# A change to a kernel

A Trainium2 kernel in raw Bass. Each change is traced through the code before it is run; then its result is given, and at the end why.

## The inputs

From the reference program:

~~~python
kernel_name = 'mk_xattn_ffn_d2_seqx_r4_d37f6e'
~~~

The reference program's inputs, by name, type and shape:

~~~text
x: float32 [8, 512, 256]
ctx_1024: float32 [8, 512, 256]
L0_xattn_ig_kernel: float32 [768, 4]
L0_xattn_ig_bias: float32 [4]
L0_xattn_fg_kernel: float32 [768, 4]
L0_xattn_fg_bias: float32 [4]
L0_xattn_outnorm_weight: float32 [4, 64]
L0_ffn_w1: float32 [256, 1024]
L0_ffn_b1: float32 [1024]
L0_ffn_w2: float32 [1024, 256]
L0_ffn_b2: float32 [256]
L1_xattn_W_Query: float32 [256, 1024]
L1_xattn_W_Key: float32 [256, 1024]
L1_xattn_W_Value: float32 [256, 1024]
L1_xattn_W_Output: float32 [1024, 256]
L1_xattn_B_Query: float32 [1024]
L1_xattn_B_Key: float32 [1024]
L1_xattn_B_Value: float32 [1024]
L1_xattn_B_Output: float32 [256]
L1_ffn_gate_w: float32 [8, 256]
L1_ffn_w1: float32 [8, 256, 256]
L1_ffn_w2: float32 [8, 256, 256]
~~~

## The kernel

This version passes the check below. Parts that the changes do not touch are left out, as marked.

~~~python
from contextlib import ExitStack
import concourse.bass as bass
from concourse import mybir
F32 = mybir.dt.float32
BF16 = mybir.dt.bfloat16
I32 = mybir.dt.int32
U32 = mybir.dt.uint32
ALU = mybir.AluOpType
ACT = mybir.ActivationFunctionType
AX = mybir.AxisListType
ds = bass.ds
P = 128
B, S, D = 8, 512, 256
# ... lines 14 to 16 left out
DC = D // P
MH, MD = 4, 64
F = 1024
FC = F // P
AH, AD = 16, 64
HP = AH // 2
E, EF = 8, 256
CAP = N // E
CT = CAP // P
# ... lines 26 to 30 left out
def sems(ctx, nc, phase, names):
    return {n: ctx.enter_context(nc.semaphore(f"{phase}_{n}")) for n in names.split()}
# ... lines 33 to 35 left out
def norm_stats_dve(dve, s, i, x_all, tmp):
    for t in range(TPB):
        ins = dve.bn_stats(tmp["stats"][:, t, :], x_all[:, ds(i * TPB + t, 1), :].rearrange("p a d -> p (a d)"))
    ins.then_inc(s["stats"], 1)
    wait_apart(dve, s["stats"], i + 1)
    for t in range(TPB):
        ins = dve.bn_aggr(tmp["mv"][:, t, :], tmp["stats"][:, t, :])
    ins.then_inc(s["mv"], 1)
    dve.wait_ge(s["mv"], i + 1)
    dve.tensor_scalar(tmp["ve"][:, :], tmp["mv"][:, :, 1], LN_EPS, None, ALU.add).then_inc(s["ve"], 1)
def norm_apply_dve(dve, s, i, x_all, tmp, wait_free):
    wait_free()
    dve.wait_ge(s["rstd"], i + 1)
    for t in range(TPB):
        ins = dve.tensor_scalar(tmp["xn"][:, t, :], x_all[:, ds(i * TPB + t, 1), :].rearrange("p a d -> p (a d)"),
                                tmp["mv"][:, t, 0:1], tmp["rstd"][:, t:t + 1], ALU.subtract, ALU.mult)
    ins.then_inc(s["xn"], 1)
# ... lines 53 to 55 left out
def norm_batch_pool(pool, s, i, tmp, minus_half):
    wait_apart(pool, s["ve"], i + 1)
    pool.tensor_tensor(tmp["rstd"][:, :], tmp["ve"][:, :], minus_half[:, 0:TPB], ALU.pow).then_inc(s["rstd"], 1)
def norm_tmp(sb, count):
    return [{"stats": sb(f"stats{n}", [P, TPB, 6], F32), "mv": sb(f"mv{n}", [P, TPB, 2], F32),
             "ve": sb(f"ve{n}", [P, TPB], F32), "rstd": sb(f"rstd{n}", [P, TPB], F32),
             "xn": sb(f"xn{n}", [P, TPB, D], F32)} for n in range(count)]
def allocator(ctx, nc, phase):
    def sb(name, shape, dt):
        return ctx.enter_context(nc.sbuf_tensor(f"{phase}_{name}", shape, dt))
    return sb
def setup(nc, c):
    with ExitStack() as ctx:
        s = sems(ctx, nc, "st", "zero cleared fill lower")
# ... lines 70 to 76 left out
                    dve.memset(c["group"][NT * g:NT * g + NT, NT * g:NT * g + NT], 1.0)
                dve.wait_ge(s["fill"], 1)
                dve.tensor_copy(c["lower_bf"][:, :], c["lower"][:, :]).then_inc(s["lower"], 1)
            @block.gpsimd
            def _(pool):
                pool.memset(c["ident"][:, :], 0.0)
                pool.memset(c["sel"][:, :, :], 0.0)
                pool.memset(c["lower"][:, :], 1.0)
                pool.memset(c["ones_row"][:, :], 1.0)
                pool.memset(c["ones_bf"][:, :], 1.0)
                pool.memset(c["minus_half"][:, :], -0.5)
                pool.memset(c["earlier"][:, :, :], 1.0).then_inc(s["zero"], 1)
                pool.wait_ge(s["zero"], 1)
                pool.affine_select(out=c["ident"][:, :], in_=c["ident"][:, :], compare_op=ALU.not_equal, fill=1.0,
                                   base=0, pattern=[[-1, P]], channel_multiplier=1)
                pool.affine_select(out=c["sel"][:, :, :], in_=c["sel"][:, :, :], compare_op=ALU.not_equal, fill=1.0,
                                   base=0, pattern=[[-1, MH], [0, P]], channel_multiplier=1)
                pool.affine_select(out=c["lower"][:, :], in_=c["lower"][:, :], compare_op=ALU.is_gt, fill=0.0,
                                   base=0, pattern=[[1, P]], channel_multiplier=-1)
                pool.affine_select(out=c["earlier"][:, :, :], in_=c["earlier"][:, :, :], compare_op=ALU.is_gt,
                                   fill=0.0, base=0, pattern=[[1, E], [-1, E]], channel_multiplier=0)
                pool.iota(c["slot"][:, :], pattern=[[1, P]], base=0, channel_multiplier=0,
                          allow_small_or_imprecise_dtypes=True)
                pool.iota(c["part"][:, :], pattern=[[0, 1]], base=0, channel_multiplier=1,
                          allow_small_or_imprecise_dtypes=True)
                pool.iota(c["tile_no"][:, :], pattern=[[1, NT]], base=0, channel_multiplier=0,
                          allow_small_or_imprecise_dtypes=True).then_inc(s["fill"], 1)
                pool.wait_ge(s["fill"], 1)
def mlstm_gates(nc, c, x, x_all, xnT_all, ctxT_all, cols, gate_rows, max_rows, ctx_in, ig_kernel, ig_bias, fg_kernel,
                fg_bias):
    R = MH * B
    GW = 36
    with ExitStack() as ctx:
        sb = allocator(ctx, nc, "mg")
        tmp = norm_tmp(sb, 2)
        ctx_s = sb("ctx", [P, 2, TPB, D], F32)
        gk_in = sb("gk_in", [P, 3 * DC, 2 * MH], F32)
        gate_w = sb("gate_w", [P, 2 * DC, GW], F32)
        gbias = sb("gbias", [GW, 1], F32)
        own = sb("own", [GW, B, S], F32)
        ig, fg, absf, efg, lfg, cums, g, gmax, logmax, floor = (
            sb(n, [R, S], F32) for n in "ig fg absf efg lfg cums g gmax logmax floor".split())
        ps = ctx.enter_context(nc.psum_tensor("mg_ps", [P, 8, 512], F32))
        XN_BANK, CTX_BANK, GATE_BANK, COL_BANK = 0, 2, 4, 6
        s = sems(ctx, nc, "mg", "x0 x1 x2 x_rest w bias wset gw ctx0 ctx1 stats mv ve rstd xn xn_turned ctx_turned xnT ctxT gates own own_stored "
                 "ig_in fg_in rows act_rows cols_ps cols max_stored")
        xv = x.rearrange("b (t p) d -> b p t d", p=P)
        cv = ctx_in.rearrange("b (t p) d -> b p t d", p=P)
        ident = c["ident"]
        BANKS_FREE = 2
        with nc.Block() as block:
            @block.sync
            def _(sp):
                def store_gates(i):
                    sp.wait_ge(s["own"], BANKS_FREE + i + 1)
                    for half in range(2):
                        sp.dma_start(gate_rows[half, ds(i, 1), :, :].rearrange("a h n -> (a h) n"),
                                     own[32 * half:32 * half + MH, ds(i, 1), :].rearrange("h a n -> h (a n)")
                                     ).then_inc(s["own_stored"], 16)
                for i in range(2):
                    sp.dma_start(x_all[:, i * TPB:(i + 1) * TPB, :], xv[i]).then_inc(s[f"x{i}"], 16)
                sp.dma_start(gk_in[:, :, 0:MH], ig_kernel.rearrange("(c p) h -> p c h", p=P)).then_inc(s["w"], 16)
                sp.dma_start(gk_in[:, :, MH:2 * MH], fg_kernel.rearrange("(c p) h -> p c h", p=P)).then_inc(s["w"], 16)
                sp.wait_ge(s["wset"], 1)
                sp.dma_start(gbias[0:MH, :], ig_bias.rearrange("(h a) -> h a", a=1)).then_inc(s["bias"], 16)
                sp.dma_start(gbias[32:32 + MH, :], fg_bias.rearrange("(h a) -> h a", a=1)).then_inc(s["bias"], 16)
                sp.dma_start(x_all[:, 2 * TPB:3 * TPB, :], xv[2]).then_inc(s["x2"], 16)
                with sp.Fori(3, B) as i:
                    sp.dma_start(x_all[:, ds(i * TPB, TPB), :], xv[ds(i, 1)].rearrange("a p t d -> p (a t) d")
                                 ).then_inc(s["x_rest"], 16)
                with sp.Fori(0, B // 2 - 1) as pair:
                    for par in range(2):
                        i = pair * 2 + par
                        store_gates(i)
                store_gates(B - 2)
                store_gates(B - 1)
                sp.wait_ge(s["own_stored"], 32 * B)
                for half, row, name in ((0, ig, "ig_in"), (1, fg, "fg_in")):
                    sp.dma_start(row[:, :], gate_rows[half].rearrange("b h n -> (b h) n")).then_inc(s[name], 16)
                sp.wait_ge(s["rows"], 5)
                sp.dma_start(max_rows.rearrange("b h n -> (b h) n"), gmax[:, :]).then_inc(s["max_stored"], 16)
                sp.wait_ge(s["max_stored"], 16)
            @block.gpsimd
            def _(pool):
                pool.memset(gbias[:, :], 0.0).then_inc(s["wset"], 1)
                with pool.Fori(0, B // 2) as pair:
                    for par in range(2):
                        norm_batch_pool(pool, s, pair * 2 + par, tmp[par], c["minus_half"])
            @block.tensor
            def _(pe):
                def turn(i, par):
                    pe.wait_ge(s["xn"], i + 1)
                    pe.wait_ge(s["xnT"], i)
                    for k in range(DC):
                        for t in range(TPB):
                            ins = pe.transpose(ps[:, XN_BANK + k, P * t:P * t + P],
                                               tmp[par]["xn"][:, t, P * k:P * k + P], ident[:, :])
                    ins.then_inc(s["xn_turned"], 1)
                    pe.wait_ge(s[f"ctx{par}"], 16 * (i // 2 + 1))
                    pe.wait_ge(s["ctxT"], i)
# ... lines 177 to 180 left out
                    ins.then_inc(s["ctx_turned"], 1)
                def gate_maps(i, par):
                    pe.wait_ge(s["xnT"], i + 1)
                    pe.wait_ge(s["ctxT"], i + 1)
                    pe.wait_ge(s["own"], i + 1)
# ... lines 186 to 189 left out
                    ins.then_inc(s["gates"], 1)
                turn(0, 0)
                pe.wait_ge(s["gw"], 5)
# ... lines 193 to 208 left out
            def _(act):
# ... lines 210 to 212 left out
                def keep_turned(i):
                    act.wait_ge(s["xn_turned"], i + 1)
                    for k in range(DC):
                        ins = act.copy(xnT_all[:, k, ds(i * S, S)], ps[:, XN_BANK + k, :])
                    ins.then_inc(s["xnT"], 1)
                    act.wait_ge(s["ctx_turned"], i + 1)
                    for k in range(DC):
                        ins = act.copy(ctxT_all[:, k, ds(i * S, S)], ps[:, CTX_BANK + k, :])
                    ins.then_inc(s["ctxT"], 1)
                def keep_gates(i, par):
                    act.wait_ge(s["gates"], i + 1)
                    act.activation(own[:, ds(i, 1), :].rearrange("h a n -> h (a n)"), ps[0:GW, GATE_BANK + par, :],
                                   ACT.Identity, bias=gbias[:, :]).then_inc(s["own"], 1)
                load_ctx(0, 0)
                load_ctx(1, 1)
                act.wait_ge(s["bias"], 32)
# ... lines 229 to 240 left out
                act.activation(lfg[:, :], efg[:, :], ACT.Ln, bias=1.0).then_inc(s["act_rows"], 1)
# ... lines 242 to 244 left out
            def _(dve):
                dve.sem_inc(s["own"], BANKS_FREE)
                dve.memset(gate_w[:, :, :], 0.0).then_inc(s["gw"], 1)
# ... lines 248 to 251 left out
                dve.wait_ge(s["gw"], 1)
                dve.wait_ge(s["w"], 16 * 2)
                for half in range(2):
                    src = gk_in[:, :, MH * half:MH * half + MH]
                    dst = gate_w[:, :, 32 * half:32 * half + MH]
                    dve.tensor_copy(dst[:, 0:DC, :], src[:, 0:DC, :]).then_inc(s["gw"], 1)
                    dve.tensor_tensor(dst[:, DC:2 * DC, :], src[:, DC:2 * DC, :], src[:, 2 * DC:3 * DC, :],
                                      ALU.add).then_inc(s["gw"], 1)
                dve.wait_ge(s["x2"], 16)
                dve.wait_ge(s["xn"], 1)
                norm_stats_dve(dve, s, 2, x_all, tmp[0])
                norm_apply_dve(dve, s, 1, x_all, tmp[1], lambda: None)
                dve.wait_ge(s["x_rest"], 16 * (B - 3))
                def stats_ahead(i, par):
                    wait_apart(dve, s["xn"], i)
                    norm_stats_dve(dve, s, i + 1, x_all, tmp[1 - par])
                    norm_apply_dve(dve, s, i, x_all, tmp[par], lambda: dve.wait_ge(s["xn_turned"], i - 1))
# ... lines 269 to 272 left out
                norm_apply_dve(dve, s, B - 1, x_all, tmp[1], lambda: dve.wait_ge(s["xn_turned"], B - 2))
# ... lines 274 to 339 left out
def mlstm_mix(nc, c, s_fin, m, x_all, xnT_all, ctxT_all, max_rows, ctx_in, outnorm):
# ... lines 341 to 346 left out
    with ExitStack() as ctx:
# ... lines 348 to 355 left out
        hT = sb("hT", [MD + 1, 2, S], F32)
        ps = ctx.enter_context(nc.psum_tensor("mm_ps", [P, 8, 512], F32))
        M_BANK, C_BANK, H_BANK, TURN_BANK = 0, 2, 5, 7
        s = sems(ctx, nc, "mm", "ones kh kl k2 qh ql mrow vaug m_ps d_exp d_masked c_ps c pv hT h_turned")
# ... lines 360 to 378 left out
        with nc.Block() as block:
            @block.sync
            def _(sp):
                def load(i, par):
# ... lines 383 to 389 left out
                    for h in range(MH):
                        own = slice(MD * (h % 2), MD * (h % 2) + MD)
                        for half in range(2):
                            sp.dma_start(k2[MD * half:MD * half + MD, par, h, :, :].bitcast(F32),
                                         k_own[own, :, h // 2, :].bitcast(F32)).then_inc(s["k2"], 16)
# ... lines 395 to 405 left out
            def _(pe):
# ... lines 407 to 411 left out
                def turn_head(u, i, par, h):
                    wait_count(pe, s_fin["hs"], u)
                    wait_apart(pe, s["hT"], u + 1)
                    for t in range(TPB):
                        ins = pe.transpose(ps[:, TURN_BANK, (MD + 1) * t:(MD + 1) * (t + 1)],
                                           hT[:, h % 2, P * t:P * t + P], c["ident"][0:MD + 1, 0:MD + 1])
# ... lines 418 to 431 left out
                def values(u, i, par, h):
                    pe.wait_ge(s["vaug"], 16 * TPB * (i + 1))
                    wait_count(pe, s["hT"], u - 1)
# ... lines 435 to 449 left out
            def _(act):
# ... lines 451 to 454 left out
                def split_queries(u, i, par, h):
                    wait_count(act, s["c_ps"], u * 3 - 3)
                    own = slice(MD * (h % 2), MD * (h % 2) + MD)
                    act.copy(q2[own, h % 2, :], xnT_all[own, h // 2, ds(i * S, S)]).then_inc(s["qh"], 1)
                def decay(u, i, par, h):
                    act.wait_ge(s["m_ps"], u + 1)
                    wait_count(act, s["c"], u * 3 - 3)
                    for t in range(TPB):
                        ins = act.activation(Dm[:, h % 2, OFF[t]:OFF[t] + LEN[t]], ps[:, M_BANK + h % 2, P * t:S],
                                             ACT.Exp, scale=-1.0, bias=m["cols"][:, 0, t, ds(u, 1)])
                    ins.then_inc(s["d_exp"], 1)
                def keep_outputs(u, i, par, h):
                    act.wait_ge(s["pv"], u + 1)
                    wait_count(act, s["h_turned"], u - 1)
                    act.copy(hT[:, h % 2, :], ps[0:MD + 1, H_BANK + h % 2, :]).then_inc(s["hT"], 1)
# ... lines 470 to 501 left out
            def _(dve):
# ... lines 503 to 515 left out
                def split_queries(u, i, par, h):
                    dve.wait_ge(s["qh"], u + 1)
                    own, other = slice(MD * (h % 2), MD * (h % 2) + MD), slice(MD - MD * (h % 2), 2 * MD - MD * (h % 2))
                    dve.tensor_tensor(q2[other, h % 2, :], xnT_all[own, h // 2, ds(i * S, S)], q2[own, h % 2, :],
# ... lines 520 to 536 left out
def mlp(nc, c, s_fin, m, x_all, xnT_all, w1, b1, w2, b2, bias_after):
    with ExitStack() as ctx:
        sb = allocator(ctx, nc, "mlp")
        tmp_in, tmp_out = norm_tmp(sb, 2)
        w1_s = sb("w1", [P, DC, F], F32)
# ... lines 542 to 544 left out
        after_s = sb("after", [P, D], F32)
        hT = sb("hT", [P, FC, S], F32)
# ... lines 547 to 549 left out
        s = sems(ctx, nc, "mlp", "w h_ps hT y_ps y b after")
        s_in = sems(ctx, nc, "mli", "stats mv ve rstd xn turned out")
        s_out = sems(ctx, nc, "mlo", "stats mv ve rstd xn turned out")
        FREE_AT_START = [s["y"], s["y_ps"], s_in["turned"], s_out["turned"], s_out["out"]]
# ... lines 554 to 558 left out
        with nc.Block() as block:
            @block.sync
            def _(sp):
                sp.dma_start(w1_s[:, :, :], w1.rearrange("(c p) f -> p c f", p=P)).then_inc(s["w"], 16)
# ... lines 563 to 580 left out
            def _(pe):
                def turn(sn, i, tmp):
                    pe.wait_ge(sn["xn"], i + 1)
                    for k in range(DC):
                        for t in range(TPB):
                            ins = pe.transpose(ps[:, TURN_BANK + k, P * t:P * t + P], tmp["xn"][:, t, P * k:P * k + P],
                                               c["ident"][:, :])
                    ins.then_inc(sn["turned"], 1)
                def step(i, first=False, last=False):
                    pe.wait_ge(s_in["out"], i + 1)
                    for f in range(FC):
                        if f >= 4:
                            pe.wait_ge(s["hT"], FC * i + f - 3)
# ... lines 594 to 596 left out
                        ins.then_inc(s["h_ps"], 1)
# ... lines 598 to 601 left out
                    pe.wait_ge(s["hT"], FC * i + FC)
                    for t in range(TPB):
                        for f in range(FC):
                            ins = pe.matmul(ps[:, Y_BANK + t // 2, D * (t % 2):D * (t % 2) + D],
                                            hT[:, f, P * t:P * t + P], w2_s[:, f, :], start=f == 0, stop=f == FC - 1)
                        if t % 2:
                            ins.then_inc(s["y_ps"], 1)
# ... lines 609 to 618 left out
            def _(act):
# ... lines 620 to 624 left out
                def step(i, first=False, last=False):
                    act.wait_ge(s["y_ps"], YB * i + 1)
                    for f in range(FC):
                        act.wait_ge(s["h_ps"], FC * i + f + 1)
                        act.activation(hT[:, f, :], ps[:, H_BANK + f % 4, :], ACT.Gelu, bias=b1_s[:, f:f + 1]
                                       ).then_inc(s["hT"], 1)
# ... lines 631 to 639 left out
            def _(dve):
# ... lines 641 to 644 left out
                def step(i, first=False, last=False):
# ... lines 646 to 650 left out
                    for bank in range(YB):
                        dve.wait_ge(s["y_ps"], YB * i + bank + 2)
# ... lines 653 to 656 left out
                        xv = x_all[:, ds(i * TPB + t, 1), :].rearrange("p a d -> p (a d)")
                        ins = dve.tensor_tensor(xv, xv, b2_s[:, :], ALU.add)
                    ins.then_inc(s["b"], 1)
                    wait_apart(dve, s["b"], i + 1)
                    norm(s_out, i, tmp_out)
                    dve.wait_ge(s_out["xn"], i + 1)
                    for t in range(TPB):
                        xv = x_all[:, ds(i * TPB + t, 1), :].rearrange("p a d -> p (a d)")
                        ins = dve.tensor_tensor(xv, xv, after_s[:, :], ALU.add)
                    ins.then_inc(s["after"], 1)
                    if first:
                        dve.wait_ge(s_fin["out"], B)
                norm(s_in, 0, tmp_in)
                dve.wait_ge(s["w"], 80)
                every_row(dve, step)
def attention(nc, c, x_all, xnT_all, ctxT_all, Wq, Wk, Wv, Wo, Bq, Bk, Bv):
    U = HP * B
    NBL = 2 * TPB
    F32R = mybir.dt.float32r
    with ExitStack() as ctx:
        sb = allocator(ctx, nc, "at")
        w_next = sb("w_next", [P, 3, DC, P], F32)
        b_next = sb("b_next", [P, 3], F32)
        w_s = sb("w", [P, 3, DC, P], F32)
        b_s = sb("b", [P, 3], F32)
        wo_s = sb("wo", [P, HP, D], F32)
        q2 = sb("q2", [P, 2, 2, S], F32R)
        k_own = sb("k_own", [P, 2, S], F32R)
        k2 = sb("k2", [P, 2, 2, 2, S], F32R)
        vT = sb("vT", [P, S], F32)
        V = sb("V", [P, 2, TPB, P], F32)
        Pr = sb("Pr", [P, 4, S], F32)
        PT = sb("PT", [P, 2, 2, TPB, S], F32)
        oT = sb("oT", [P, S], F32)
        nmax = sb("nmax", [P, 4], F32)
        rsum = sb("rsum", [P, 4], F32)
        rinv = sb("rinv", [P, 4], F32)
        ps = ctx.enter_context(nc.psum_tensor("at_ps", [P, 8, 512], F32))
        S_BANK, T_BANK, A_BANK, O_BANK, Y_BANK = 0, 2, 4, 6, 7
        s = sems(ctx, nc, "at", "w wo scaled q_ps qh ql k_ps kh kl k2 v_ps vT vturned V s_ps nmax exp rinv pn t_ps "
                 "pt_v pt_a pv oT y_ps x")
        w_dram = [W.rearrange("(c p) n -> p c n", p=P) for W in (Wq, Wk, Wv)]
        b_dram = [b.rearrange("(a p) -> p a", p=P) for b in (Bq, Bk, Bv)]
        wo_dram = Wo.rearrange("(a p) d -> p a d", p=P)
        LOADS = 6
        ON_ACT = (4, 5)
        BY_ACT = [sum(j in ON_ACT for j in range(n)) for n in range(NBL + 1)]
        BY_DVE = [n - BY_ACT[n] for n in range(NBL + 1)]
        def every_unit(eng, body, begin_pair=None):
            body(0, 0, first=True)
            with eng.Fori(0, HP - 1) as hp:
                if begin_pair:
                    begin_pair(hp)
                with eng.Fori(0, B // 2 - 2) as pair:
                    body(hp * B + pair * 2 + 1, 1)
                    body(hp * B + pair * 2 + 2, 0)
                body(hp * B + (B - 3), 1)
                body(hp * B + (B - 2), 0, switch=hp)
                body(hp * B + (B - 1), 1)
                body(hp * B + B, 0)
            with eng.Fori(0, B // 2 - 1) as pair:
                body(pair * 2 + (U - B + 1), 1)
                body(pair * 2 + (U - B + 2), 0)
            body(U - 1, 1, last=True)
            body(U, 0, drain=True)
        def wait_turned_copies(eng, u, n):
            eng.wait_ge(s["pt_v"], u * BY_DVE[NBL] + BY_DVE[n])
            if BY_ACT[n]:
                eng.wait_ge(s["pt_a"], u * BY_ACT[NBL] + BY_ACT[n])
        with nc.Block() as block:
            @block.sync
            def _(sp):
                def load_qkv(hp):
                    for k in range(3):
                        sp.dma_start(w_next[:, k, :, :], w_dram[k][:, :, ds(hp * P, P)]).then_inc(s["w"], 16)
                        sp.dma_start(b_next[:, k:k + 1], b_dram[k][:, ds(hp, 1)], allow_slow_non_contiguous=True
                                     ).then_inc(s["w"], 16)
                def double_keys(u, par):
                    sp.wait_ge(s["kh"], u + 1)
                    sp.wait_ge(s["kl"], u + 1)
                    for h in range(2):
                        for half in range(2):
                            sp.dma_start(k2[AD * half:AD * half + AD, par, h, :, :].bitcast(F32),
                                         k_own[AD * h:AD * h + AD, :, :].bitcast(F32)).then_inc(s["k2"], 16)
                load_qkv(0)
                sp.dma_start(wo_s[:, :, :], wo_dram).then_inc(s["wo"], 16)
                double_keys(0, 0)
                def body(u, par, first=False, last=False, switch=None, drain=False):
                    if drain or last:
                        return
                    double_keys(u + 1, 1 - par)
# ... lines 748 to 752 left out
            def _(pe):
# ... lines 754 to 804 left out
                def output(u, half):
# ... lines 806 to 811 left out
                    ins.then_inc(s["y_ps"], 1)
# ... lines 813 to 833 left out
            def _(act):
                def queries(u, par):
                    act.wait_ge(s["q_ps"], u + 1)
                    for h in range(2):
                        own = slice(AD * h, AD * h + AD)
                        ins = act.activation(q2[own, par, h, :], ps[own, A_BANK, :], ACT.Identity, bias=b_s[own, 0:1])
                    ins.then_inc(s["qh"], 1)
                def keys(u):
# ... lines 842 to 844 left out
                    act.activation(k_own[:, 0, :], ps[:, A_BANK + 1, :], ACT.Identity, bias=b_s[:, 1:2]
                                   ).then_inc(s["kh"], 1)
                def values(u):
                    act.wait_ge(s["v_ps"], u + 1)
                    act.wait_ge(s["vturned"], u)
                    act.activation(vT[:, :], ps[:, A_BANK, :], ACT.Identity, bias=b_s[:, 2:3]).then_inc(s["vT"], 1)
                def body(u, par, first=False, last=False, switch=None, drain=False):
                    ahead = not last and not drain
                    for j in range(NBL):
# ... lines 854 to 856 left out
                        if not drain:
# ... lines 858 to 860 left out
                            act.activation(Pr[:, j % 4, :], ps[:, S_BANK + j % 2, :], ACT.Exp,
                                           bias=nmax[:, j % 4:j % 4 + 1], accum_out=rsum[:, j % 4:j % 4 + 1]
# ... lines 863 to 869 left out
                        if not drain and j - 2 in ON_ACT:
# ... lines 871 to 891 left out
            def _(dve):
                def queries(u, par):
                    dve.wait_ge(s["qh"], u + 1)
                    for h in range(2):
                        own, other = slice(AD * h, AD * h + AD), slice(AD - AD * h, 2 * AD - AD * h)
                        ins = dve.scalar_tensor_tensor(out=q2[other, par, h, :], in0=ps[own, A_BANK, :],
                                                       scalar=b_s[own, 0:1], in1=q2[own, par, h, :], op0=ALU.add,
# ... lines 899 to 915 left out
                def keep(u, par, j):
                    if j in ON_ACT:
# ... lines 918 to 922 left out
                def add_out(u, half):
                    dve.wait_ge(s["y_ps"], 2 * u + half + 1)
# ... lines 925 to 964 left out
def logits(nc, c, landed, x_all, gate_w, rows, lg, out):
    with ExitStack() as ctx:
        sb = allocator(ctx, nc, "lo")
        tmp = norm_tmp(sb, 2)
        gw = sb("gw", [E, D], F32)
        gT = sb("gT", [P, DC, E], F32)
        xT = sb("xT", [P, 2, DC, S], F32)
        ps = ctx.enter_context(nc.psum_tensor("lo_ps", [P, 8, 512], F32))
        TURN_BANK, L_BANK, G_BANK = 0, 4, 6
        s = sems(ctx, nc, "lo", "gw gT_ps gT stats mv ve rstd xn turned xT l_ps lg stored0 stored1")
# ... lines 975 to 982 left out
        with nc.Block() as block:
            @block.sync
            def _(sp):
                rv = rows.rearrange("(b t p) d -> b p t d", p=P, t=TPB)
                def step(i, par):
                    sp.wait_ge(s["xn"], i + 1)
                    sp.dma_start(rv[ds(i, 1), :, :, 0:D].rearrange("a p t d -> p (a t) d"),
                                 tmp[par]["xn"][:, :, :]).then_inc(s[f"stored{par}"], 16)
                sp.dma_start(gw[:, :], gate_w).then_inc(s["gw"], 16)
                every_row(step)(sp)
                sp.dma_start(out[0:N, :].rearrange("(t p) d -> p t d", p=P), x_all[:, :, :]).then_inc(landed, 16)
                sp.dma_start(out[N:N + SPARE, :], c["zeros"][:, :]).then_inc(landed, 16)
# ... lines 995 to 1000 left out
            def _(dve):
                def step(i, par):
# ... lines 1003 to 1006 left out
                    if not (isinstance(i, int) and i == B - 1):
                        if not (isinstance(i, int) and i == 0):
                            wait_apart(dve, s["xn"], i)
# ... lines 1010 to 1023 left out
            def _(pe):
                def turn(i, par):
                    pe.wait_ge(s["xn"], i + 1)
                    for k in range(DC):
                        for t in range(TPB):
                            ins = pe.transpose(ps[:, TURN_BANK + DC * par + k, P * t:P * t + P],
                                               tmp[par]["xn"][:, t, P * k:P * k + P], c["ident"][:, :])
                    ins.then_inc(s["turned"], 1)
                def map_gates(i, par):
                    pe.wait_ge(s["xT"], i + 1)
                    if not (isinstance(i, int) and i < 2):
                        pe.wait_ge(s["lg"], i - 1)
                    for t in range(TPB):
                        for k in range(DC):
                            ins = pe.matmul(ps[:, L_BANK + par, E * t:E * t + E], xT[:, par, k, P * t:P * t + P],
                                            gT[:, k, :], start=k == 0, stop=k == DC - 1)
                    ins.then_inc(s["l_ps"], 1)
                pe.wait_ge(s["gw"], 16)
                for k in range(DC):
                    ins = pe.transpose(ps[:, G_BANK, E * k:E * k + E], gw[:, P * k:P * k + P], c["ident"][0:E, 0:E])
# ... lines 1044 to 1059 left out
            def _(act):
                def keep_turned(i, par):
                    act.wait_ge(s["turned"], i + 1)
                    for k in range(DC):
                        ins = act.copy(xT[:, par, k, :], ps[:, TURN_BANK + DC * par + k, :])
                    ins.then_inc(s["xT"], 1)
# ... lines 1066 to 1078 left out
def router(nc, c, lg, rows, prob, final, chunk, slot):
    with ExitStack() as ctx:
# ... lines 1081 to 1083 left out
        before = sb("before", [P, NT, E], F32)
# ... lines 1085 to 1105 left out
        s = sems(ctx, nc, "ro", "stored v key key_ps count found T_ps ones_mm pre_mm prob exp built")
# ... lines 1107 to 1115 left out
        STEPS = list(range(2, -25, -1))
        with nc.Block() as block:
# ... lines 1118 to 1128 left out
            def _(pe):
# ... lines 1130 to 1135 left out
                for n in range(len(STEPS)):
# ... lines 1137 to 1139 left out
                pe.wait_ge(s["count"], len(STEPS) + 1)
                pe.matmul(ps[:, 2, 0:E], c["ones_row"][:, 0:P], T_diag[:, :], start=True, stop=True
                          ).then_inc(s["T_ps"], 1)
                pe.wait_ge(s["built"], 1)
                pe.matmul(ps[:, 0, 0:E], c["ones_bf"][:, :], cnt_b[:, :], start=True, stop=True).then_inc(s["ones_mm"], 1)
                for n in range(2):
                    pe.wait_ge(s["built"], 2 + n)
# ... lines 1147 to 1150 left out
            def _(dve):
# ... lines 1152 to 1164 left out
                for e in range(E):
                    own = prob[:, :, e:e + 1]
                    if e:
                        dve.tensor_tensor(pair_a[:, :, e, 0:e], prob[:, :, 0:e], own.broadcast_to([P, NT, e]), ALU.is_ge)
                    if e < E - 1:
                        ins = dve.tensor_tensor(pair_a[:, :, e, e + 1:E], prob[:, :, e + 1:E],
                                                own.broadcast_to([P, NT, E - 1 - e]), ALU.is_gt)
# ... lines 1172 to 1183 left out
                def count(which):
                    v(dve.tensor_tensor(t2[:, :, :], key, over_t(which), ALU.is_lt))
                    v(dve.tensor_reduce(cnt[:, :], t2[:, :, :].rearrange("p t e -> p e t"), AX.X, ALU.add))
                    dve.tensor_copy(cnt_b[:, :], cnt[:, :]).then_inc(s["built"], 1)
                dve.wait_ge(s["key_ps"], 1)
                v(dve.tensor_copy(key_rows[:, :, :], ps[:, 2, 0:2 * P].rearrange("p (a q) -> p a q", a=2)))
                for k, bit in enumerate(STEPS):
# ... lines 1191 to 1218 left out
                v(dve.tensor_tensor(t1[:, :, :], key, over_t(T[:, :]), ALU.is_equal))
                dve.tensor_copy(flat(mask_b), flat(t1)).then_inc(s["built"], 1)
                ranks(0)
                v(dve.tensor_tensor(pos[:, :, :], pos[:, :, :], over_t(need[:, :]), ALU.is_lt))
                v(dve.tensor_tensor(t1[:, :, :], t1[:, :, :], pos[:, :, :], ALU.mult))
                v(dve.tensor_tensor(t1[:, :, :], t1[:, :, :], t2[:, :, :], ALU.add))
                v(dve.tensor_tensor(final[:, :, :], t1[:, :, :], sel[:, :, :], ALU.mult))
                dve.tensor_copy(flat(mask_b), flat(final)).then_inc(s["built"], 1)
                ranks(1)
                v(dve.tensor_scalar(flat(chunk), flat(pos), float(P), None, ALU.is_ge))
                for k in range(2, CT):
                    v(dve.tensor_scalar(flat(t1), flat(pos), float(P * k), None, ALU.is_ge))
                    v(dve.tensor_tensor(chunk[:, :, :], chunk[:, :, :], t1[:, :, :], ALU.add))
                v(dve.scalar_tensor_tensor(out=slot[:, :, :], in0=chunk[:, :, :], scalar=-float(P), in1=pos[:, :, :],
                                           op0=ALU.mult, op1=ALU.add))
                v(dve.tensor_scalar(flat(slot), flat(slot), 1.0, None, ALU.add))
                v(dve.tensor_tensor(slot[:, :, :], slot[:, :, :], final[:, :, :], ALU.mult))
                v(dve.tensor_scalar(flat(slot), flat(slot), -1.0, None, ALU.add))
                v(dve.tensor_scalar(c["spare"][:, :], c["part"][:, :], float(N), None, ALU.add))
def experts(nc, c, landed, rows, out, w1, w2, chunk, slot):
    EC = EF // P
    with ExitStack() as ctx:
        sb = allocator(ctx, nc, "ex")
        w1_in = sb("w1_in", [P, 2, EC, D], F32)
        w2_in = sb("w2_in", [P, 2, DC, EF], F32)
        w1T = sb("w1T", [P, 2, DC, EF], F32)
        w2T = sb("w2T", [P, 2, EC, D], F32)
        is_chunk = sb("is_chunk", [P, NT, CT], F32)
        onehot = sb("onehot", [P, 2, NT, P], BF16)
        number = sb("number", [P, 2, NT, 3, CT], BF16)
        sums = sb("sums", [P, 3, CT], F32)
        tok = sb("tok", [P, CT], F32)
        away = sb("away", [P, CT], F32)
        idx_get = sb("idx_get", [P, E, CT], I32)
        idx_put = sb("idx_put", [P, E, CT], I32)
        valid = sb("valid", [P, E, CT], F32)
        ix = sb("ix", [P, 2, 2, CT], I32)
        xg = sb("xg", [P, 2, CT, ROW], F32)
        sc = sb("sc", [P, CT], F32)
        xT = sb("xT", [P, 2, DC, CAP], F32)
        hT = sb("hT", [P, EC, CAP], F32)
        y = sb("y", [P, 2, CT, D], F32)
        ps = ctx.enter_context(nc.psum_tensor("ex_ps", [P, 8, 512], F32))
        W_BANK, SLOT_BANK, X_BANK, H_BANK, Y_BANK = 0, 1, 2, 4, 6
        s = sems(ctx, nc, "ex", "w0 w1 ix ix_put got0 got1 w_ps wT x_ps xT sc h_ps hT y_ps y put landed chunk_of built slot_ps lists lists_v ids")
        def every_expert(eng, step):
            step(0, 0)
            with eng.Fori(0, E // 2 - 2) as pair:
                step(pair * 2 + 1, 1)
                step(pair * 2 + 2, 0)
            for e in range(E - 3, E):
                step(e, e % 2)
        def there(e):
            return not isinstance(e, int) or e < E
        def is_first(e):
            return isinstance(e, int) and e == 0
        def is_last(e):
            return isinstance(e, int) and e == E - 1
        with nc.Block() as block:
            @block.sync
            def _(sp):
                def load(e, par):
                    sp.dma_start(w1_in[:, par, :, :], w1[ds(e, 1)].rearrange("a (c p) d -> p (a c) d", p=P)
                                 ).then_inc(s[f"w{par}"], 16)
                    sp.dma_start(w2_in[:, par, :, :], w2[ds(e, 1)].rearrange("a (c p) f -> p (a c) f", p=P)
                                 ).then_inc(s[f"w{par}"], 16)
                load(0, 0)
                load(1, 1)
                with sp.Fori(1, E // 2) as pair:
                    for par in range(2):
                        e = pair * 2 + par
                        sp.wait_ge(s["w_ps"], 2 * (e - 1))
                        load(e, par)
            @block.gpsimd
            def _(pool):
                def gather(e, par):
                    if not (isinstance(e, int) and e < 2):
                        wait_apart(pool, s["x_ps"], e - 1)
                        wait_apart(pool, s["sc"], e - 1)
                    wait_apart(pool, s["ids"], e + 1)
                    pool.tensor_copy(ix[:, par, 0, :], idx_get[:, ds(e, 1), :].rearrange("p a t -> p (a t)")
                                     ).then_inc(s["ix"], 1)
                    wait_apart(pool, s["ix"], e + 1)
                    for t in range(CT):
                        pool.indirect_dma_start(
                            out=xg[:, par, t, :], out_offset=None, in_=rows,
                            in_offset=bass.IndirectOffsetOnAxis(ap=ix[:, par, 0, t:t + 1], axis=0)
                        ).then_inc(s[f"got{par}"], 16)
                def step(e, par):
                    if not is_last(e):
                        gather(e + 1, 1 - par)
                    if not is_first(e):
                        wait_apart(pool, s["put"], 16 * CT * e)
                    pool.sem_inc(s["landed"], 1)
                    pool.tensor_copy(ix[:, par, 1, :], idx_put[:, ds(e, 1), :].rearrange("p a t -> p (a t)")
                                     ).then_inc(s["ix_put"], 1)
                    wait_apart(pool, s["ix_put"], e + 1)
                    wait_apart(pool, s["y"], e + 1)
                    for t in range(CT):
                        pool.indirect_dma_start(
                            out=out, out_offset=bass.IndirectOffsetOnAxis(ap=ix[:, par, 1, t:t + 1], axis=0),
                            in_=y[:, par, t, :], in_offset=None, compute_op=ALU.add).then_inc(s["put"], 16)
                gather(0, 0)
                pool.wait_ge(landed, 32)
                every_expert(pool, step)
                pool.wait_ge(s["put"], 16 * CT * E)
            @block.tensor
            def _(pe):
                def turn_w1(e, par):
                    pe.wait_ge(s[f"w{par}"], 32 * (e // 2 + 1))
                    if not is_first(e):
                        pe.wait_ge(s["wT"], 2 * e)
# ... lines 1331 to 1334 left out
                    ins.then_inc(s["w_ps"], 1)
                def turn_w2(e, par):
                    pe.wait_ge(s["wT"], 2 * e + 1)
# ... lines 1338 to 1341 left out
                    ins.then_inc(s["w_ps"], 1)
                def sum_numbers(e, par):
                    pe.wait_ge(s["built"], e + 1)
                    if not is_first(e):
                        pe.wait_ge(s["lists"], e)
# ... lines 1347 to 1350 left out
                    ins.then_inc(s["slot_ps"], 1)
                def turn_tokens(e, par):
                    pe.wait_ge(s[f"got{par}"], 16 * CT * (e // 2 + 1))
                    if not is_first(e):
                        pe.wait_ge(s["xT"], e)
# ... lines 1356 to 1359 left out
                    ins.then_inc(s["x_ps"], 1)
                def step(e, par):
                    if not is_last(e):
                        turn_w1(e + 1, 1 - par)
                    pe.wait_ge(s["wT"], 2 * e + 2)
                    pe.wait_ge(s["xT"], e + 1)
                    for f in range(EC):
                        for k in range(DC):
                            ins = pe.matmul(ps[:, H_BANK + f, :], w1T[:, par, k, P * f:P * f + P], xT[:, par, k, :],
                                            start=k == 0, stop=k == DC - 1)
                        ins.then_inc(s["h_ps"], 1)
                    if not is_last(e):
                        turn_w2(e + 1, 1 - par)
                    pe.wait_ge(s["hT"], EC * (e + 1))
                    if not is_first(e):
                        pe.wait_ge(s["y"], e)
                    for t in range(CT):
                        for f in range(EC):
                            ins = pe.matmul(ps[:, Y_BANK + t // 2, D * (t % 2):D * (t % 2) + D],
                                            hT[:, f, P * t:P * t + P], w2T[:, par, f, :], start=f == 0,
                                            stop=f == EC - 1)
                    ins.then_inc(s["y_ps"], 1)
# ... lines 1382 to 1392 left out
            def _(act):
                def keep_w1(e, par):
                    act.wait_ge(s["w_ps"], 2 * e + 1)
                    act.copy(w1T[:, par, :, :], ps[:, W_BANK, :].rearrange("p (k f) -> p k f", k=DC)
                             ).then_inc(s["wT"], 1)
                def keep_w2(e, par):
                    act.wait_ge(s["w_ps"], 2 * e + 2)
                    act.copy(w2T[:, par, :, :], ps[:, W_BANK, :].rearrange("p (f d) -> p f d", f=EC)
                             ).then_inc(s["wT"], 1)
                def keep_tokens(e, par):
                    act.wait_ge(s["x_ps"], e + 1)
                    for k in range(DC):
                        ins = act.copy(xT[:, par, k, :], ps[:, X_BANK + k, :])
                    ins.then_inc(s["xT"], 1)
                def step(e, par):
                    if not is_last(e):
                        keep_w1(e + 1, 1 - par)
                    if not is_first(e):
                        act.wait_ge(s["y_ps"], e)
                    for f in range(EC):
                        act.wait_ge(s["h_ps"], EC * e + f + 1)
                        act.activation(hT[:, f, :], ps[:, H_BANK + f, :], ACT.Gelu).then_inc(s["hT"], 1)
                    if not is_last(e):
                        keep_w2(e + 1, 1 - par)
                        keep_tokens(e + 1, 1 - par)
                keep_w1(0, 0)
                keep_w2(0, 0)
                keep_tokens(0, 0)
                every_expert(act, step)
            @block.vector
            def _(dve):
                def build(e, par):
                    if not is_first(e):
                        dve.wait_ge(s["built"], e)
                    dve.tensor_tensor(is_chunk[:, :, :],
                                      c["slot"][:, 0:CT].rearrange("p (a q) -> p a q", a=1).broadcast_to([P, NT, CT]),
                                      chunk[:, :, ds(e, 1)].broadcast_to([P, NT, CT]), ALU.is_equal
                                      ).then_inc(s["chunk_of"], 1)
                    if not (isinstance(e, int) and e < 2):
                        dve.wait_ge(s["slot_ps"], e - 1)
                    dve.tensor_tensor(onehot[:, par, :, :],
                                      c["slot"][:, :].rearrange("p (a q) -> p a q", a=1).broadcast_to([P, NT, P]),
                                      slot[:, :, ds(e, 1)].broadcast_to([P, NT, P]), ALU.is_equal)
                    dve.wait_ge(s["chunk_of"], e + 1)
                    dve.tensor_tensor(number[:, par, :, 0, :], is_chunk[:, :, :],
                                      c["tile_no"][:, :].rearrange("p (t a) -> p t a", a=1).broadcast_to([P, NT, CT]),
                                      ALU.mult)
                    dve.tensor_scalar(number[:, par, :, 1, :], is_chunk[:, :, :], c["part"][:, 0:1], None, ALU.mult)
                    dve.tensor_copy(number[:, par, :, 2, :], is_chunk[:, :, :]).then_inc(s["built"], 1)
                def read(e):
                    STEPS = 4
                    def v(ins, k):
                        ins.then_inc(s["lists_v"], 1)
                        dve.wait_ge(s["lists_v"], STEPS * e + k)
                    def of_e(a):
                        return a[:, ds(e, 1), :].rearrange("p a t -> p (a t)")
                    dve.wait_ge(s["slot_ps"], e + 1)
                    dve.tensor_copy(sums[:, :, :], ps[:, SLOT_BANK, 0:3 * CT].rearrange("p (a k) -> p a k", a=3)
                                    ).then_inc(s["lists"], 1)
                    dve.wait_ge(s["lists"], e + 1)
                    v(dve.scalar_tensor_tensor(out=tok[:, :], in0=sums[:, 0, :], scalar=float(P), in1=sums[:, 1, :],
                                               op0=ALU.mult, op1=ALU.add), 1)
                    v(dve.tensor_copy(of_e(valid), sums[:, 2, :]), 2)
                    v(dve.tensor_scalar(away[:, :], sums[:, 2, :], -1.0, 1.0, ALU.mult, ALU.add), 3)
                    v(dve.tensor_copy(of_e(idx_get), tok[:, :]), 4)
                    dve.scalar_tensor_tensor(out=of_e(idx_put), in0=away[:, :], scalar=c["spare"][:, 0:1],
                                             in1=tok[:, :], op0=ALU.mult, op1=ALU.add).then_inc(s["ids"], 1)
                    dve.wait_ge(s["ids"], e + 1)
                def step(e, par):
                    if not is_first(e):
                        dve.wait_ge(s["y"], e)
                    dve.wait_ge(s[f"got{par}"], 16 * CT * (e // 2 + 1))
                    dve.tensor_tensor(sc[:, :], xg[:, par, :, ds(e + D, 1)].rearrange("p t a -> p (t a)"),
                                      valid[:, ds(e, 1), :].rearrange("p a t -> p (a t)"), ALU.mult
                                      ).then_inc(s["sc"], 1)
                    dve.wait_ge(s["sc"], e + 1)
                    dve.wait_ge(s["y_ps"], e + 1)
                    if not is_first(e):
                        dve.wait_ge(s["landed"], e)
                    for t in range(CT):
                        ins = dve.tensor_scalar(y[:, par, t, :],
                                                ps[:, Y_BANK + t // 2, D * (t % 2):D * (t % 2) + D],
                                                sc[:, t:t + 1], None, ALU.mult)
                    ins.then_inc(s["y"], 1)
                    if there(e + 2):
                        read(e + 2)
                    if there(e + 3):
                        build(e + 3, 1 - par)
                build(0, 0)
                read(0)
                build(1, 1)
                read(1)
                build(2, 0)
                every_expert(dve, step)
def build(nc, a, rows, gate_rows, max_rows, out):
    with ExitStack() as ctx:
        sb = allocator(ctx, nc, "k")
        x_all = sb("x", [P, NT, D], F32)
        c = {"ident": sb("ident", [P, P], F32), "sel": sb("sel", [MH, MH, P], F32), "lower": sb("lower", [P, P], F32),
# ... lines 1492 to 1496 left out
        landed = ctx.enter_context(nc.semaphore("k_landed"))
        setup(nc, c)
        with ExitStack() as mid:
            sbm = allocator(mid, nc, "m")
            ctxT_all = sbm("ctxT", [P, DC, N], F32)
            xnT_all = sbm("xnT", [P, DC, N], F32)
            with ExitStack() as mix:
# ... lines 1504 to 1508 left out
                s_fin = sems(mix, nc, "mf", "w hs fin fin_pow out")
# ... lines 1510 to 1523 left out
        with ExitStack() as mid:
            lg = allocator(mid, nc, "r")("lg", [P, NT, E], F32)
            logits(nc, c, landed, x_all, a["L1_ffn_gate_w"], rows, lg, out)
            router(nc, c, lg, rows, prob, final, chunk, slot)
        experts(nc, c, landed, rows, out, a["L1_ffn_w1"], a["L1_ffn_w2"], chunk, slot)
# ... lines 1529 to 1549 left out
~~~

## The check

Each version is built for the chip and then run in the instruction-level simulator with its race detector on. The run must end, and the outputs must be finite and agree with the reference within bounds. A version can fail by a data race, a semaphore race, a deadlock, NaN or inf, wrong values, a read of memory that it has not written, or a refusal by the build. The simulator fills memory that was never written with NaN and refuses most reads of bytes that still belong to an earlier tile.

## Change 1, to the kernel above

~~~diff
--- before.py
+++ after.py
@@ -699,7 +699,7 @@
         b_dram = [b.rearrange("(a p) -> p a", p=P) for b in (Bq, Bk, Bv)]
         wo_dram = Wo.rearrange("(a p) d -> p a d", p=P)
         LOADS = 6
-        ON_ACT = (4, 5)
+        ON_ACT = (4, 6)
         BY_ACT = [sum(j in ON_ACT for j in range(n)) for n in range(NBL + 1)]
         BY_DVE = [n - BY_ACT[n] for n in range(NBL + 1)]
         def every_unit(eng, body, begin_pair=None):
~~~

### Trace

1. The diff has one hunk, in `attention`: `ON_ACT = (4, 5)` becomes `(4, 6)`. It moves one of the `NBL` turned blocks of each unit between ScalarE and VectorE. It touches the derived lists `BY_ACT` and `BY_DVE`, semaphores `pt_a` and `pt_v`, the guard in `keep` on VectorE, the guard `j - 2 in ON_ACT` on ScalarE, and through them `PT` and the banks from `T_BANK = 2`. No shape or allocation changes.

2. Constants. `S` is 512 and `P` is 128. `PT` is `[P, 2, 2, TPB, S]`, and the rearrange `"b (t p) d -> b p t d", p=P` splits 512 rows into 4 tiles per batch, so `TPB` is 4 and `NBL = 2 * TPB` is 8. Blocks are numbered 0 to 7. `U = HP * B` is 8 * 8 = 64 units.

3. Lists by hand. Before: `BY_ACT` = [0,0,0,0,0,1,2,2,2] and `BY_DVE` = [0,1,2,3,4,4,4,5,6]. After: `BY_ACT` = [0,0,0,0,0,1,1,2,2] and `BY_DVE` = [0,1,2,3,4,4,5,5,6]. Do the per-unit totals move? `BY_ACT[8]` stays 2 and `BY_DVE[8]` stays 6. The base terms in `wait_turned_copies` are therefore unchanged: ScalarE still owes two `pt_a` counts per unit.

4. VectorE side. `def keep(u, par, j):` opens with `if j in ON_ACT:`. Block 5 now goes past that guard and block 6 enters it. The guarded body is left out, but the separate counts `BY_DVE[n] = n - BY_ACT[n]` only make sense if VectorE does not produce `pt_v` for a block in `ON_ACT`. Six blocks, 0, 1, 2, 3, 5 and 7, remain for VectorE, which agrees with `BY_DVE[8]` = 6.

5. ScalarE side. Does ScalarE reach both of its blocks? The loop is `for j in range(NBL):`, and the copy sits under `if not drain and j - 2 in ON_ACT:`. By hand after the change: j = 0 gives -2, j = 1 gives -1, j = 2 gives 0, j = 5 gives 3, j = 6 gives 4 (a hit), j = 7 gives 5 (no hit now). Block 6 would need j = 8, which `range(8)` never yields. Before the change j = 6 and j = 7 hit blocks 4 and 5, the last two the lag of two admits. One copy per unit is lost from this guard.

6. Could another line copy block 6, for instance in the next unit's j = 0? Lines 863 to 869 and 871 to 891 are left out. The printed guard uses `not drain`, meaning that it serves the current unit only and has no carried-over block; a carried block would need a test such as j + 6 in `ON_ACT`, and none is printed. The verdict rests on the printed guard, with that gap as the remaining doubt.

7. Consequence for the waits. `eng.wait_ge(s["pt_a"], u * BY_ACT[NBL] + BY_ACT[n])` for u = 0 and n = 7 or 8 asks for `pt_a` >= 2. ScalarE supplies 1 from unit 0, for block 4. Could unit 1 supply the second? Its block 4 must first be transposed into the turned banks, on `t_ps`, by TensorE. TensorE is the engine that reuses the two banks from `T_BANK` and needs the complete `PT` for its product, so it depends on the copies of unit 0 first. The exact placement of its calls, lines 754 to 804, is left out.

8. Does the count recover later in any case? Over all units ScalarE produces 64 increments, while the wait for u = 63 with n = 8 asks for 63 * 2 + 2 = 128. The count cannot reach it on any schedule, wherever the calls stand, provided some engine waits for a whole unit before its product. The Trainium skill's page on debugging hangs names an unsatisfiable set of semaphore waits as a usual cause of a kernel-level hang.

9. Bank question. Blocks 4 and 6 have the same parity, whereas 4 and 5 had opposite parity. If the turned banks alternate by block, is a collision possible? Reuse is ordered by the `pt_v` and `pt_a` thresholds: n = 5 asks for 4 and 1, n = 6 for 5 and 1, n = 7 for 5 and 2. These follow the new ownership exactly. Nothing here points to an unordered access ahead of the stall.

10. Could stale `PT` data be consumed first, as NaN or wrong values? That would require a product to run without block 6, but its wait on `pt_a` is the one that never closes, so the stall precedes the read.

11. Ranking. The missing ScalarE copy of block 6 is the first fault and does not depend on timing: two `pt_a` counts per unit are demanded and the printed guard gives one. The forecast is a deadlock in `attention`, with TensorE waiting on `pt_a` and the other engines stopping behind it. The only way to a pass is a carried-over copy in the omitted lines.

Verdict before the run: it deadlocks (chance of passing: 12 in 100).

### Result

The version deadlocked.

~~~text
DeadlockException: Deadlock detected!
simulate(): machine quiescent with 16 timeline(s) still parked — deadlock:
  Core 0: PE waits for ACT, ACT waits for PE.
  The program has branches, so an instruction said to be still to come may never run.
  Core 0: PE is stuck at I-4393 (Matmult, kernel.py:792): at_pt_a (Sem197) is 1 and must be >= 2. ACT I-5982 (TensorCopy, kernel.py:873) would add 1, but comes 15 instructions after I-5957, where ACT is stuck; 8 more instructions would add to it.
  Core 0: ACT is stuck at I-5957 (EventSemaphore, just before kernel.py:850): at_v_ps (Sem186) is 2 and must be >= 3. PE I-4401 (Matmult, kernel.py:765) would add 1, but comes 6 instructions a
~~~

## Trying a fix

Step 5 found it: in unit 0 the guard admits block 4 alone, so `at_pt_a` is 1 where PE, kernel.py:792, needs 2; ACT's `at_v_ps` wait, 2 against 3, follows. Blocks 3 and 5 keep the changed spacing and fall at j = 5 and 7. The message is cut.

~~~diff
--- before.py
+++ after.py
@@ -700,5 +700,5 @@
         wo_dram = Wo.rearrange("(a p) d -> p a d", p=P)
         LOADS = 6
-        ON_ACT = (4, 6)
+        ON_ACT = (3, 5)
         BY_ACT = [sum(j in ON_ACT for j in range(n)) for n in range(NBL + 1)]
         BY_DVE = [n - BY_ACT[n] for n in range(NBL + 1)]
~~~

ScalarE now makes two `pt_a` increments per unit, and `BY_ACT` becomes [0,0,0,0,1,1,2,2,2], still totalling 2 with 6 for VectorE. The thresholds follow the new owners. The copy of block 3 comes at j = 5, likely after the next unit's values. The risk lies in the left-out copy lines: an index that assumes blocks from 4 upward, or a TensorE wait for block 3 ahead of work ScalarE needs first. Both look less likely than a pass. Chance of passing: 80 in 100.

The patched version passed the check.

The run confirms that `(3, 5)` completes with right values and no race reported; the patched version was not run on a chip. It cures the fault: both blocks pass the lag, so `pt_a` gains two a unit. Given up are block 6 on ScalarE and block 4's old place there; block 5, which the change gave to VectorE, is back on ScalarE, so only the spacing of the changed pair is kept. That the left-out copy lines take block 3, a guess before the run, holds. No printed line bounds `ON_ACT`.

## Why change 1 failed

The rule comes from the code: `j - 2 in ON_ACT` inside `for j in range(NBL):` reaches blocks up to `NBL - 3`, so each entry of `ON_ACT` must be 5 or less, while the counts accept any entry up to 7. Before the change `(4, 5)` kept to that by its values alone. A chip would hang too: the waits are unsatisfiable by the code's own counts, a usual cause of a hang on the debugging page (not run).

The trace in hindsight. The forecast was right. Step 5 decided it, and the result confirms the deadlock that step 11 forecast; the circle through ScalarE's `v_ps` wait comes from the message.

One step is false. Step 1 says the hunk "moves one of the `NBL` turned blocks"; two change owner, block 5 to VectorE and block 6 to ScalarE, as step 4 then has it. The other counts hold: both lists, 64 `pt_a` increments against 128.

Step 7 left open whether unit 1's copy could lend the missing count; the message settles that, since that copy, likely the one it names, stands behind the `v_ps` wait. Step 6's doubt about a carried-over copy in left-out lines is settled as well: the message counts one copy and 8 more to come, one for each of the nine undrained bodies that `every_unit` writes after the first. Step 4 rested on the unprinted body of `keep`, and step 9's bank alternation is a guess. The patched version passed with blocks 3 and 5, which also share a parity, so equal parity alone is not a fault.

To carry over. When a table of work items is reassigned between engines, run the loop that serves them with its lag, and check that every listed index is reached before trusting semaphore totals computed from the same table.
